# A change to a kernel

A Trainium2 kernel in raw Bass. Each change is traced through the code before it is run; then its result is given, and at the end why.

## The inputs

From the reference program:

~~~python
kernel_name = 'mk_adaln_d2_jaxref_r8_f7e1dc'
~~~

The reference program's inputs, by name, type and shape:

~~~text
L0_attn_hidden_states: float32 [2, 1024, 256]
L0_attn_in_proj_w: float32 [1024, 256]
L0_attn_conv_w: float32 [512, 4]
L0_attn_conv_b: float32 [512]
L0_attn_x_proj_w: float32 [48, 512]
L0_attn_dt_proj_w: float32 [512, 16]
L0_attn_dt_proj_b: float32 [512]
L0_attn_A_log: float32 [512, 16]
L0_attn_D: float32 [512]
L0_attn_out_proj_w: float32 [256, 512]
L0_ffn_router_w: float32 [8, 256]
L0_ffn_gate_w: float32 [8, 688, 256]
L0_ffn_up_w: float32 [8, 688, 256]
L0_ffn_down_w: float32 [8, 256, 688]
L0_c: float32 [2, 256]
L0_wmod: float32 [256, 1536]
L1_attn_Wq: float32 [3, 256, 256]
L1_attn_Wk: float32 [3, 256, 256]
L1_attn_Wv: float32 [3, 256, 256]
L1_attn_fc_w: float32 [256, 256]
L1_attn_fc_b: float32 [256]
L1_ffn_norm1_w: float32 [256]
L1_ffn_norm2_w: float32 [256]
L1_ffn_wq: float32 [256, 2048]
L1_ffn_wk: float32 [256, 512]
L1_ffn_wv: float32 [256, 512]
L1_ffn_wo: float32 [2048, 256]
L1_ffn_gate_w: float32 [256, 8]
L1_ffn_w1: float32 [8, 256, 512]
L1_ffn_w3: float32 [8, 256, 512]
L1_ffn_w2: float32 [8, 512, 256]
L1_c: float32 [2, 256]
L1_wmod: float32 [256, 1536]
~~~

## The kernel

This version passes the check below. Parts that the changes do not touch are left out, as marked.

~~~python
from contextlib import ExitStack, contextmanager
import numpy as np
import concourse.bass as bass
from concourse import mybir
P = 128
F32 = mybir.dt.float32
BF16 = mybir.dt.bfloat16
F32R = mybir.dt.float32r
I32 = mybir.dt.int32
U32 = mybir.dt.uint32
ALU = mybir.AluOpType
ACT = mybir.ActivationFunctionType
AX_X = mybir.AxisListType.X
B, L, D = 2, 1024, 256
NT = B * L // P
TB = L // P
KC = D // P
EPS = 1e-5
DI, NS, DTR, DC = 512, 16, 16, 4
CD = DI // P
EXP = 8
SLOT_TILES = 2 * NT + EXP - 1
AH = 3
H, KV, HD = 16, 4, 128
REP = H // KV
SA, CA, GA, SB, CB, GB = range(6)
class Own:
    def __init__(self, eng, sem):
        self.eng, self.sem, self.base, self.n = eng, sem, 0, 0
    def mark(self, ins):
        ins.then_inc(self.sem, 1)
        self.n += 1
    def wait(self):
        self.eng.wait_ge(self.sem, self.base + self.n)
# ... lines 35 to 38 left out
    def turn(self, i, count, per):
        base, n = self.base, self.n
        self.base, self.n = base + n + i * per, 0
        yield
        assert self.n == per, self.n
        self.base, self.n = base, n + count * per
def ds(i, n=1):
    return bass.ds(i, n)
# ... lines 47 to 49 left out
def flat(ap):
    return ap.rearrange("p a b -> p (a b)")
def dve_rstd(dve, own, src, nrm, g, turn, rms):
    st, mean, var, sd, rstd, t = nrm
# ... lines 54 to 65 left out
    dve.tensor_scalar(var[:, :], var[:, :], EPS, None, ALU.add).then_inc(g.s_var, 1)
    dve.wait_ge(g.s_sd, g.norms + turn)
# ... lines 68 to 72 left out
def act_sqrt(act, nrm, g, turn):
    st, mean, var, sd, rstd, t = nrm
    act.wait_ge(g.s_var, g.norms + turn)
    act.activation(sd[:, :], var[:, :], ACT.Sqrt).then_inc(g.s_sd, 1)
# ... lines 77 to 79 left out
def over(ap, n):
    p, d = ap.shape
    return ap.rearrange("p (a d) -> p a d", a=1).to_broadcast([p, n, d])
def modvec(mod, b, which):
    return mod[:, ds(b), ds(which * D, D)].rearrange("p a d -> p (a d)")
def modulation(nc, g, layer, c_in, wmod, first=None):
    ctx = ExitStack()
    with ctx:
        sb = lambda n, s, d=F32: ctx.enter_context(nc.sbuf_tensor(f"m{layer}_{n}", s, d))
        sem = lambda n: ctx.enter_context(nc.semaphore(f"m{layer}_{n}"))
        cT, sc, w = sb("cT", [P, KC, B]), sb("sc", [P, KC, B]), sb("w", [P, KC, 6 * D])
# ... lines 91 to 96 stand in the diff
        @block.sync
        def _(sp):
            with nc.allow_non_contiguous_dma(reason="256 values"):
                for b in range(B):
                    for k in range(KC):
                        sp.dma_start(cT[:, k, b:b + 1], c_in[b, k * P:(k + 1) * P].rearrange("(p a) -> p a", a=1)).then_inc(s_in, 16)
            sp.dma_start(w[:, :, :], wmod.rearrange("(k p) n -> p k n", p=P)).then_inc(s_in, 16)
            if first is not None:
                n = first(sp, g.s_io)
                sp.wait_ge(g.s_io, 16 * n)
# ... lines 107 to 114 stand in the diff
            act.activation(sc[:, :, :], cT[:, :, :], ACT.Silu).then_inc(s_silu, 1)
            act_sqrt(act, g.nrm, g, 1)
            for b in range(B):
                act.wait_ge(s_mm, layer * B + b + 1)
                act.activation(mod[:, b, :], ps[:, 4 * b:4 * b + 3, :].rearrange("p a n -> p (a n)"),
                               ACT.Copy).then_inc(s_raw, 1)
        @block.tensor
        def _(pe):
            pe.wait_ge(s_silu, layer + 1)
# ... lines 124 to 130 left out
        def _(dve):
# ... lines 132 to 135 left out
            dve.wait_ge(s_raw, (layer + 1) * B)
# ... lines 137 to 142 left out
            own(dve.tensor_scalar(size[:, :, :, :], size[:, :, :, :], 0.25, None, ALU.max))
            for b in range(B):
                own(dve.scalar_tensor_tensor(v[:, b, 2:6:3, :], sign[:, b, :, :], 1.0, size[:, b, :, :],
                                             ALU.subtract, ALU.mult))
    g.norms += 1
def mamba(nc, g, w_in, conv_w, conv_b, xproj, dtw, dtb, a_log, dskip, w_out):
# ... lines 149 to 410 stand in the diff
    def __call__(self, shape, dtype=F32):
        n = 1
        for s in shape:
            n *= s
        words = n // 2 if dtype == BF16 else n
        v = self.ap[:, self.at:self.at + words]
# ... lines 417 to 431 left out
def moe(nc, g, layer, F, router, gate_w, up_w, down_w, hs=None, norm_w=None, out=None):
    ctx = ExitStack()
    with ctx:
        sb = lambda n, s, d=F32: ctx.enter_context(nc.sbuf_tensor(f"e{layer}_{n}", s, d))
        sem = lambda n: g.moe_sems[n]
        x, mod, ps, ident = g.x, g.mod, g.ps, g.ident
# ... lines 438 to 440 left out
        NF = len(FCH)
        FULL = F // P
        HALF = NF // 2
        S = SLOT_TILES
        W = D + EXP
        RING = 4
# ... lines 447 to 450 left out
        xn = sb("xn", [P, NT, W])
        nrm = norm_buffers(sb, f"e{layer}_n")
# ... lines 453 to 462 left out
        xT, hT = c([2, KC * P]), c([2, NF * P])
# ... lines 464 to 471 left out
        cmpt, idv, id1, pad = c([S, EXP - 1]), c([2, S]), c([S]), c([S])
# ... lines 473 to 490 left out
        res = scr.rearrange("p (a b) -> p a b", a=NT)
        rows = nc.dram_tensor(f"e{layer}_rows", [ROWS + P, W], F32, kind="Internal").ap()
        acc = nc.dram_tensor(f"e{layer}_acc", [ROWS + P, D], F32, kind="Internal").ap()
        s_in, s_acc, s_rows, s_pad = sem("in"), sem("acc"), sem("rows"), sem("pad")
        s_w = [sem(f"w{e}") for e in range(EXP)]
        s_own, s_nrm, s_xn, s_wt = sem("own"), sem("nrm"), sem("xn"), sem("wt")
        s_cols, s_modT, s_res = sem("cols"), sem("modT"), sem("res")
# ... lines 498 to 505 stand in the diff
        NIN = 2 + (norm_w is not None)
        WPER = 16 * (3 + (FULL < NF))
        @block.sync
        def _(sp):
            sp.dma_start(cst[:, :], g.d["moec"]).then_inc(s_in, 16)
            sp.dma_start(rw[:, :, :], router.rearrange("(k p) e -> p k e", p=P)).then_inc(s_in, 16)
            if norm_w is not None:
                sp.dma_start(nwb[:, :], norm_w.rearrange("(a n) -> a n", a=1).to_broadcast([P, D])).then_inc(s_in, 16)
# ... lines 514 to 523 left out
            if hs is None:
                sp.wait_ge(s_xn, 1)
            else:
                sp.wait_ge(s_nrm, NG)
            sp.dma_start(rows[0:ROWS, 0:D].rearrange("(j p) d -> p j d", p=P), xn[:, :, 0:D]).then_inc(s_rows, 16)
            sp.wait_ge(s_wt, 1)
            with nc.allow_non_contiguous_dma(reason="8 weights of a token"):
                sp.dma_start(rows[0:ROWS, D:W].rearrange("(j p) d -> p j d", p=P), xn[:, :, D:W]).then_inc(s_rows, 16)
# ... lines 532 to 544 left out
        def _(pool):
            if hs is not None:
                for b in range(B):
# ... lines 548 to 551 left out
                    ins = pool.tensor_tensor(x[:, v, :], x[:, v, :], res[:, v, :], ALU.add)
# ... lines 553 to 572 left out
        def _(act):
            act_sqrt(act, nrm, g, 1)
            for r in range(NG):
# ... lines 576 to 580 left out
                for k in range(KC):
                    if hs is None:
                        q = (r // (NG // B)) * 2 * KC + k
                        ins = act.activation(xTg[:, r % 2, k, :], ps[:, 2 * (r % 2) + k, :], ACT.Identity,
# ... lines 585 to 625 left out
            def turn(r):
                if r >= 2:
                    pe.wait_ge(s_xT, r - 1)
                pe.wait_ge(s_nrm, r + 1)
                for k in range(KC):
                    for t in range(4):
                        tr = pe.transpose(ps[:, 2 * (r % 2) + k, t * P:(t + 1) * P],
                                          xn[:, 4 * r + t, k * P:(k + 1) * P], ident[:, :])
                tr.then_inc(s_tr, 1)
# ... lines 635 to 853 left out
def attn1(nc, g, wq, wk, wv, fc_w, fc_b):
    ctx = ExitStack()
    with ctx:
        sb = lambda n, s, d=F32: ctx.enter_context(nc.sbuf_tensor(f"a1_{n}", s, d))
        sem = lambda n: ctx.enter_context(nc.semaphore(f"a1_{n}"))
        x, mod, ps, ident = g.x, g.mod, g.ps, g.ident
# ... lines 860 to 862 left out
        nrm = g.nrm
        HI, LO = 0, 1
        THREE = ((HI, HI), (HI, LO), (LO, HI))
        hT = [sb("hT" + half, [P, KC, L], F32R) for half in ("hi", "lo")]
# ... lines 867 to 870 left out
        xn = flat(e[:, :, :]).rearrange("p (a b) -> p a b", a=TB)
        aT = e
        LAG = 2
        RING = LAG + 1
# ... lines 875 to 879 left out
        s_in, s_own, s_xn = sem("in"), sem("own"), sem("xn")
        s_tr, s_hT, s_hl = sem("tr"), sem("hT"), sem("hl")
# ... lines 882 to 886 left out
        s_aT, s_res = sem("aT"), sem("res")
# ... lines 888 to 891 left out
        def pair(i):
            return flat(ps[:, 2 * i:2 * i + 2, :])
# ... lines 894 to 954 left out
            def values(b, h, m):
                at = (b * AH + h) * TB + m
                q = (h * TB + m) % RING
                pe.wait_ge(s_vs, at + 1)
                pe.wait_ge(s_el, at + 1)
                for c in range(KC):
                    for t in range(2):
                        for x_, y_ in THREE:
                            mm = pe.matmul(ps[:, 4 + 2 * c + t, :], vh[x_][:, q, c * P:(c + 1) * P], eh[y_][:, q, t * 512:(t + 1) * 512],
                                           start=(h == 0 and m == 0 and x_ == y_), stop=(h == AH - 1 and m == TB - 1 and x_ == LO))
                mm.then_inc(s_av, 1)
# ... lines 966 to 1099 left out
def attn2(nc, g, hs, norm_w, wq, wk, wv, wo):
    ctx = ExitStack()
    with ctx:
        sb = lambda n, s, d=F32: ctx.enter_context(nc.sbuf_tensor(f"a2_{n}", s, d))
        sem = lambda n: ctx.enter_context(nc.semaphore(f"a2_{n}"))
        x, mod, ps, ident = g.x, g.mod, g.ps, g.ident
        SCALE = 1.0 / float(np.sqrt(HD))
        nrm = norm_buffers(sb, "a2_n")
# ... lines 1108 to 1115 left out
        hT, wh, qT, kT, v, eT = ([
            sb(n + half, shape, F32R) for half in ("hi", "lo")] for n, shape in (
            ("hT", [P, KC, L]), ("wh", [P, KC, WC]), ("qT", [P, REP, L]), ("kT", [P, L]), ("v", [P, TB, HD]), ("eT", [P, 3, REP * P])))
        THREE = ((HI, HI), (HI, LO), (LO, HI))
        e = sb("e", [P, 2, REP, L])
        xn = e[:, 1, 0:2, :].rearrange("p a (b d) -> p (a b) d", d=D)
# ... lines 1122 to 1132 left out
        def pair(i, w=L, p=slice(0, P)):
            return flat(ps[p, 2 * i:2 * i + 2, :])[:, 0:w]
# ... lines 1135 to 1163 left out
        steps = sequence()
# ... lines 1165 to 1174 left out
        bank = {x: (4, 5, 7)[r % 3] for r, x in enumerate(ring)}
# ... lines 1176 to 1238 left out
                        dve.tensor_tensor(eT[LO][:, k % 3, :], ps[:, bank["turn", i, j], :], eT[HI][:, k % 3, :].bitcast(F32),
                                          ALU.subtract).then_inc(s["eTlow"], 1)
# ... lines 1241 to 1363 left out
        def _(pe):
            pe.wait_ge(s["cst"], 1)
            with pe.Fori(0, B) as b:
# ... lines 1367 to 1398 left out
                def body(kv, follows):
# ... lines 1400 to 1402 left out
                    def scores(i, h):
# ... lines 1404 to 1411 left out
                        for t in range(-(-w // 512)):
                            c0, c1 = t * 512, min(w, t * 512 + 512)
                            last = c1 == w
# ... lines 1415 to 1430 left out
                    for what, i, j in steps:
# ... lines 1432 to 1442 left out
                        elif what == "turn":
# ... lines 1444 to 1447 left out
                            for h in range(REP):
                                tr = pe.transpose(ps[:, bank[what, i, j], h * P:(h + 1) * P], e[:, i % 2, h, j * P:(j + 1) * P], ident[:, :])
# ... lines 1450 to 1471 left out
def program(nc, d, out):
    g = Shared()
    ctx = ExitStack()
    with ctx:
        g.x = ctx.enter_context(nc.sbuf_tensor("x", [P, NT, D], F32))
        g.mod = ctx.enter_context(nc.sbuf_tensor("mod", [P, B, 6 * D], F32))
        g.ident = ctx.enter_context(nc.sbuf_tensor("ident", [P, P], F32))
        g.ps = ctx.enter_context(nc.psum_tensor("ps", [P, 8, 512], F32))
        g.s_var, g.s_sd = (ctx.enter_context(nc.semaphore(n)) for n in ("var", "sd"))
# ... lines 1481 to 1489 stand in the diff
            return 2
        modulation(nc, g, 0, d["c0"], d["wmod0"], first)
        mamba(nc, g, d["w_in"], d["conv_w"], d["conv_b"], d["xproj"], d["dtw"], d["dtb"], d["a_log"], d["dskip"], d["w_out"])
        moe(nc, g, 0, 688, d["router0"], d["g0"], d["u0"], d["d0"])
        modulation(nc, g, 1, d["c1"], d["wmod1"])
        attn1(nc, g, d["q1"], d["k1"], d["v1"], d["fcw"], d["fcb"])
        hsctx = ExitStack()
        with hsctx:
            hs = hsctx.enter_context(nc.sbuf_tensor("hs", [P, NT, D], F32))
            attn2(nc, g, hs, d["n1"], d["wq"], d["wk"], d["wv"], d["wo"])
            moe(nc, g, 1, 512, d["router1"], d["g1"], d["u1"], d["d1"], hs, d["n2"], out)
def kernel(**inputs):
    import concourse.bacc as _bacc
    from concourse.bass_utils import run_bass_kernel_spmd as _run
    a = {k: np.asarray(v) for k, v in inputs.items()}
# ... lines 1505 to 1517 stand in the diff
    k = np.arange
    row16 = (k(NT) * P).astype(np.float32)
    row16[0] = -1
    wide = lambda v: T(np.broadcast_to(v.reshape(1, -1).astype(np.float32), (P, v.size)))
    freq = np.float32(1.0) / np.power(np.float32(1e6), k(0, HD, 2, dtype=np.float32) / np.float32(HD))
    ang = (k(L, dtype=np.float32)[:, None] * freq[None, :]).T
# ... lines 1524 to 1548 left out
~~~

## The check

Each version is built for the chip and then run in the instruction-level simulator with its race detector on. The run must end, and the outputs must be finite and agree with the reference within bounds. A version can fail by a data race, a semaphore race, a deadlock, NaN or inf, wrong values, a read of memory that it has not written, or a refusal by the build. The simulator fills memory that was never written with NaN and refuses most reads of bytes that still belong to an earlier tile.

## Change 1, to the kernel above

~~~diff
--- before.py
+++ after.py
@@ -91,6 +91,8 @@
         sign, size = sb("sign", [P, B, 2, D]), sb("size", [P, B, 2, D])
         s_in, s_silu, s_mm, s_raw = g.mod_sems
         s_own = sem("own")
+        if layer == 0:
+            g.spent.append(s_own)
         LOADED = 16 * (B * KC + 1)
         mod, ps = g.mod, g.ps
         block = ctx.enter_context(nc.Block())
@@ -107,8 +109,8 @@
         if layer == 1:
             @block.gpsimd
             def _(pool):
-                for sem_of_layer_0 in g.moe_sems.values():
-                    pool.sem_clear(sem_of_layer_0)
+                for spent in g.spent:
+                    pool.sem_clear(spent)
         @block.scalar
         def _(act):
             act.wait_ge(s_in, (layer + 1) * LOADED)
@@ -149,262 +151,415 @@
     ctx = ExitStack()
     with ctx:
         sb = lambda n, s, d=F32: ctx.enter_context(nc.sbuf_tensor(f"mb_{n}", s, d))
-        sem = lambda n: ctx.enter_context(nc.semaphore(f"mb_{n}"))
-        x, mod, ps, ident = g.x, g.mod, g.ps, g.ident
-        win = sb("win", [P, KC, 2 * DI])
-        wx = sb("wx", [P, CD, 2 * NS + DTR])
-        wdt = sb("wdt", [DTR, DI])
-        wout = sb("wout", [P, CD, D])
+        x, mod, ps, ident, nrm = g.x, g.mod, g.ps, g.ident, g.nrm
+        def sem(n):
+            s = ctx.enter_context(nc.semaphore(f"mb_{n}"))
+            g.spent.append(s)
+            return s
+        st, mean, var, sd, rstd, t_unused = nrm
+        BK = B * CD
+        NIT = BK * NS
+        bb, dg = sb("bb", [P, NS, L]), sb("dg", [P, NS, L])
+        ud = sb("ud", [P, 2, 2, L])
+        xz, h, dbx, hts = sb("xz", [P, 2, L]), sb("h", [P, 2, L]), sb("dbx", [P, 2, L]), sb("hts", [P, 2, L])
         cw, cb, db, dsk = sb("cw", [P, CD, DC]), sb("cb", [P, CD]), sb("db", [P, CD]), sb("dsk", [P, CD])
         am = sb("am", [P, CD, NS])
-        sel, sel_f = sb("sel", [96, 32], BF16), sb("sel_f", [96, 32])
-        nrm = g.nrm
-        xp = sb("xp", [P, CD, L + DC - 1])
-        z, xa, u = sb("z", [P, CD, L]), sb("xa", [P, CD, L]), sb("u", [P, CD, L])
-        bb = sb("bb", [P, NS, L])
+        ct = sb("ct", [P, B, TB * NS])
         xn = bb[:, 0:2, :].rearrange("p a (t d) -> p (a t) d", d=D)
-        hT = bb[:, 2:4, :]
-        xc = bb[:, 4:8, :]
-        relu_v = bb[:, 4:8, :]
-        abs_v = bb[:, 8:12, :]
-        rest = bb[0:32, 15, :]
-        xdt = sb("xdt", [DTR, L])
-        mid = sb("mid", [32, L], BF16)
-        parts = sb("parts", [96, L], BF16)
-        dbx, h = sb("dbx", [P, 2, L]), sb("h", [P, 2, L])
-        s_in = sem("in")
-        s_own = sem("own")
-        s_sel = sem("sel")
-        s_pad = sem("pad")
-        s_am = sem("am")
-        s_xn = sem("xn")
-        s_tr, s_hT = sem("tr"), sem("hT")
-        s_ip = sem("ip")
-        s_xp, s_z = sem("xp"), sem("z")
-        s_tap, s_conv, s_xa = sem("tap"), sem("conv"), sem("xa")
-        s_xd, s_parts = sem("xd"), sem("parts")
-        s_dt = sem("dt")
-        s_abs, s_exp, s_log, s_u = sem("abs"), sem("exp"), sem("log"), sem("u")
-        s_bps = sem("bps")
-        s_bb = [sem("bb_even"), sem("bb_odd")]
-        HALF = NS // 2
-        s_c, s_da, s_dbx = sem("c"), sem("da"), sem("dbx")
-        s_g, s_y, s_gated = sem("g"), sem("y"), sem("gated")
-        s_op, s_res = sem("op"), sem("res")
+        hT = [bb[:, 2:4, :], bb[:, 4:6, :]]
+        win = bb[:, 6:8, :]
+        xa = [bb[:, 8:12, :], bb[:, 12:16, :]]
+        dtv, abs_v = bb[:, 0:4, :], bb[:, 4:8, :]
+        words = ud[:, :, :, :].rearrange("p a b l -> p (a b l)")
+        XPW = L + DC - 1
+        xp = words[:, 0:2 * XPW].rearrange("p (a l) -> p a l", a=2)
+        wx = words[:, 2 * L + 64:2 * L + 64 + CD * 80].rearrange("p (k n) -> p k n", k=CD)
+        wdt = words[0:DTR, 3 * L:3 * L + DI]
+        xc, zr, ur, dgr = h[:, :, :], xz[:, :, :], dbx[:, :, :], h[:, :, :]
+        xd = [hts[0:80, 0, :], hts[0:80, 1, :]]
+        gt = [[bb[:, k, :] for k in range(CD)], [bb[:, 4 + k, :] for k in range(CD - 1)] + [xz[:, 0, :]]]
+        wout = bb[:, 7, :].rearrange("p (k n) -> p k n", k=CD)
+        tmp = h[:, 0, 0:2 * D].rearrange("p (a d) -> p a d", a=2)
+        dram = lambda n, s: nc.dram_tensor(f"mb_{n}", s, F32, kind="Internal").ap()
+        d_u, d_dt, d_xa, d_z, d_g = (dram(n, [BK, P, L]) for n in ("du", "ddt", "dxa", "dz", "dgat"))
+        d_b, d_dg = dram("db_rows", [B, NS, L]), dram("ddiag", [NS, P, L])
+        s_in, s_win, s_own, s_am, s_pad = sem("in"), sem("win"), sem("own"), sem("am"), sem("pad")
+        s_xn, s_tr, s_ip, s_ev = sem("xn"), sem("tr"), sem("ip"), sem("ev")
+        s_tap, s_conv, s_xa, s_z = sem("tap"), sem("conv"), sem("xa"), sem("z")
+        s_dbl, s_xd, s_ctp, s_ct, s_dg = sem("dbl"), sem("xd"), sem("ctp"), sem("ct"), sem("dg")
+        s_dt, s_abs, s_exp, s_log, s_sp, s_u = sem("dt"), sem("abs"), sem("exp"), sem("log"), sem("sp"), sem("u")
+        s_zout, s_uout = [sem("zout0"), sem("zout1")], [sem("uout0"), sem("uout1")]
+        s_xaout, s_dtout, s_bout = sem("xaout"), [sem("dtout0"), sem("dtout1")], sem("bout")
+        s_dgout = g.dgout_sems
+        s_ud, s_xz, s_gout = [sem("ud0"), sem("ud1")], sem("xz"), sem("gout")
+        s_bb, s_dgin = [sem(f"bb{q}") for q in range(NS // 2)], [sem(f"dgin{q}") for q in range(NS // 2)]
+        s_da, s_dbx, s_h, s_tp, s_ht, s_y = sem("da"), sem("dbx"), sem("h"), sem("tp"), sem("ht"), sem("y")
+        s_skip, s_gated, s_gin, s_op, s_res = sem("skip"), sem("gated"), sem("gin"), sem("op"), sem("res")
         block = ctx.enter_context(nc.Block())
         def pair(i):
             return flat(ps[:, 2 * i:2 * i + 2, :])
         @block.sync
         def _(sp):
-            loads = [(win[:, :, :], w_in.rearrange("(k p) n -> p k n", p=P)),
-                     (wx[:, :, :], xproj.rearrange("(k p) n -> p k n", p=P)),
-                     (wdt[:, :], dtw), (wout[:, :, :], w_out.rearrange("(k p) n -> p k n", p=P)),
-                     (cw[:, :, :], conv_w.rearrange("(k p) n -> p k n", p=P)),
-                     (cb[:, :], conv_b), (db[:, :], dtb), (dsk[:, :], dskip),
-                     (am[:, :, :], a_log.rearrange("(k p) n -> p k n", p=P)), (sel_f[:, :], g.sel_dram)]
+            sp.dma_start(win, w_in.rearrange("(k p) n -> p k n", p=P)).then_inc(s_win, 16)
+            loads = [(cw[:, :, :], conv_w.rearrange("(k p) n -> p k n", p=P)), (cb[:, :], conv_b), (db[:, :], dtb),
+                     (dsk[:, :], dskip), (am[:, :, :], a_log.rearrange("(k p) n -> p k n", p=P)),
+                     (wx, xproj.rearrange("(k p) n -> p k n", p=P)), (wdt, dtw)]
             for dst, src in loads:
                 sp.dma_start(dst, src).then_inc(s_in, 16)
-            sp.wait_ge(s_in, 16 * len(loads))
-        LOADED = 160
+            def spill_z(b, k):
+                sp.wait_ge(s_z, 2 * (b * CD + k) + 2)
+                sp.dma_start(d_z[b * CD + k], zr[:, k % 2, :]).then_inc(s_zout[k % 2], 16)
+            def spill_xa(b, k):
+                sp.wait_ge(s_xa, b * CD + k + 1)
+                sp.dma_start(d_xa[b * CD + k], xa[b][:, k, :]).then_inc(s_xaout, 16)
+            for k in range(CD):
+                spill_z(0, k)
+            for k in range(CD):
+                spill_xa(0, k)
+            for k in range(CD):
+                spill_z(1, k)
+            for k in range(CD):
+                spill_xa(1, k)
+            for b in range(B):
+                sp.wait_ge(s_xd, b + 1)
+                sp.dma_start(d_b[b], xd[b][64:80, :]).then_inc(s_bout, 16)
+            for b in range(B):
+                for k in range(CD):
+                    sp.wait_ge(s_sp, b * CD + k + 1)
+                    sp.dma_start(d_dt[b * CD + k], dtv[:, k, :]).then_inc(s_dtout[b], 16)
+                    sp.wait_ge(s_u, b * CD + k + 1)
+                    sp.dma_start(d_u[b * CD + k], ur[:, k % 2, :]).then_inc(s_uout[k % 2], 16)
+            def load_ud(kk):
+                if kk >= 2:
+                    sp.wait_ge(s_dbx, (kk - 1) * NS)
+                    sp.wait_ge(s_da, (kk - 1) * NS)
+                sp.dma_start(ud[:, kk % 2, 0, :], d_u[kk]).then_inc(s_ud[kk % 2], 16)
+                sp.dma_start(ud[:, kk % 2, 1, :], d_dt[kk]).then_inc(s_ud[kk % 2], 16)
+            def load_xz(kk):
+                if kk > 0:
+                    sp.wait_ge(s_gated, kk)
+                    sp.dma_start(d_g[kk - 1], xz[:, 0, :]).then_inc(s_gout, 16)
+                    sp.wait_ge(s_gout, 16 * kk)
+                sp.dma_start(xz[:, 0, :], d_xa[kk]).then_inc(s_xz, 16)
+                sp.dma_start(xz[:, 1, :], d_z[kk]).then_inc(s_xz, 16)
+            def load_rows(b, q):
+                if b > 0:
+                    sp.wait_ge(s_dbx, (b * CD - 1) * NS + 2 * q + 2)
+                with nc.allow_non_contiguous_dma(reason="one row for all partitions"):
+                    sp.dma_start(bb[:, 2 * q:2 * q + 2, :], d_b[b, 2 * q:2 * q + 2, :].rearrange(
+                        "(a n) l -> a n l", a=1).to_broadcast([P, 2, L])).then_inc(s_bb[q], 16)
+            def load_diag(b, q):
+                sp.wait_ge(s_y, (b * CD - 1) * NS + 2 * q + 2)
+                sp.dma_start(dg[:, 2 * q:2 * q + 2, :], d_dg[2 * q:2 * q + 2].rearrange("n p l -> p n l")).then_inc(s_dgin[q], 16)
+            for q in range(2):
+                sp.wait_ge(s_dtout[q], 16 * CD)
+                sp.wait_ge(s_uout[q], 16 * CD)
+                sp.wait_ge(s_zout[q], 16 * CD)
+            sp.wait_ge(s_xaout, 16 * BK)
+            sp.wait_ge(s_bout, 16 * B)
+            load_ud(0)
+            for q in range(NS // 2):
+                load_rows(0, q)
+            load_ud(1)
+            load_xz(0)
+            for q in range(2):
+                sp.wait_ge(s_dgout[q], 16 * NS // 2)
+            for kk in range(1, BK):
+                if kk + 1 < BK:
+                    load_ud(kk + 1)
+                if kk == CD:
+                    for q in range(NS // 2):
+                        load_rows(1, q)
+                        load_diag(1, q)
+                load_xz(kk)
+            last = (BK - 1) * NS
+            sp.wait_ge(s_dbx, last + 8)
+            sp.dma_start(wout, w_out.rearrange("(k p) n -> p k n", p=P)).then_inc(s_gin, 16)
+            for b in range(B):
+                for k in range(CD - b):
+                    sp.dma_start(gt[b][k], d_g[b * CD + k]).then_inc(s_gin, 16)
+            sp.wait_ge(s_gin, 16 * BK)
         @block.vector
         def _(dve):
             own = Own(dve, s_own)
-            for primed in (s_g, s_gated, s_res):
-                dve.sem_inc(primed, 1)
             dve.memset(xp[:, :, 0:DC - 1], 0.0).then_inc(s_pad, 1)
-            with dve.Fori(0, B) as b, own.turn(b, B, TB + 1 + CD * 2 + 4 + CD + CD * (NS + 1) + TB):
-                st, mean, var, sd, rstd, t = nrm
+            def normalised(b):
+                if b > 0:
+                    dve.wait_ge(s_tr, 4 * b)
                 for j in range(TB):
                     c = b * TB + j
-                    own.mark(dve.tensor_scalar(xn[:, j, :], flat(x[:, ds(c), :]), mean[:, ds(c)], rstd[:, ds(c)],
+                    own.mark(dve.tensor_scalar(xn[:, j, :], x[:, c, :], mean[:, c:c + 1], rstd[:, c:c + 1],
                                                ALU.subtract, ALU.mult))
                 own.wait()
-                own(dve.tensor_tensor(xn, xn, over(modvec(mod, b, CA), TB), ALU.mult))
-                dve.tensor_tensor(xn, xn, over(modvec(mod, b, SA), TB), ALU.add).then_inc(s_xn, 1)
+                own(dve.tensor_tensor(xn, xn, over(mod[:, b, CA * D:(CA + 1) * D], TB), ALU.mult))
+                dve.tensor_tensor(xn, xn, over(mod[:, b, SA * D:(SA + 1) * D], TB), ALU.add).then_inc(s_xn, 1)
+            def conv(b):
                 for k in range(CD):
                     dve.wait_ge(s_tap, b * CD + k + 1)
                     for tap in range(DC - 1):
-                        ins = dve.scalar_tensor_tensor(xc[:, k, :], xp[:, k, tap:tap + L], cw[:, k, tap:tap + 1],
-                                                       xc[:, k, :], ALU.mult, ALU.add)
+                        ins = dve.scalar_tensor_tensor(xc[:, k % 2, :], xp[:, k % 2, tap:tap + L], cw[:, k, tap:tap + 1],
+                                                       xc[:, k % 2, :], ALU.mult, ALU.add)
                         if tap < DC - 2:
                             own(ins)
                         else:
                             ins.then_inc(s_conv, 1)
-                dve.wait_ge(s_xd, b + 1)
-                bc = flat(ps[0:32, 0:2, :])
-                own.mark(dve.tensor_copy(xdt[:, :], flat(ps[32:48, 0:2, :])))
-                own(dve.tensor_copy(parts[0:32, :], bc))
-                own(dve.tensor_tensor(rest, bc, parts[0:32, :], ALU.subtract))
-                own(dve.tensor_copy(mid[:, :], rest))
-                dve.tensor_copy(parts[32:64, :], mid[:, :])
-                dve.tensor_tensor(parts[64:96, :], rest, mid[:, :], ALU.subtract).then_inc(s_parts, 1)
+            def split_xd(b):
+                dve.wait_ge(s_dbl, b + 1)
+                dve.tensor_copy(xd[b], flat(ps[0:80, 2 * b:2 * b + 2, :])).then_inc(s_xd, 1)
+            def columns(b):
+                dve.wait_ge(s_ctp, b + 1)
+                dve.tensor_copy(ct[:, b, :], ps[:, 2 * b, 0:TB * NS]).then_inc(s_ct, 1)
+            def steps(b):
                 for k in range(CD):
-                    dve.wait_ge(s_log, b * CD + k + 1)
-                    own(dve.tensor_tensor(xp[:, k, DC - 1:], relu_v[:, k, :], abs_v[:, k, :], ALU.add))
-                    dve.tensor_tensor(u[:, k, :], xp[:, k, DC - 1:], xa[:, k, :], ALU.mult).then_inc(s_u, 1)
-                for n in range(1, NS, 2):
-                    dve.wait_ge(s_bps, b * NS + n + 1)
-                    dve.tensor_copy(bb[:, n, :], pair(n % 4)).then_inc(s_bb[1], 1)
-                with dve.Fori(0, CD) as k, own.turn(k, CD, NS + 1):
-                    for n in range(NS):
-                        at = (b * CD + k) * NS + n
-                        dve.wait_ge(s_da, at + 1)
-                        dve.wait_ge(s_dbx, at + 1)
-                        if n >= 2:
-                            dve.wait_ge(s_y, at - 1)
-                        own.mark(dve.tensor_tensor_scan(h[:, n % 2, :], pair(2 + n % 2), dbx[:, n % 2, :], 0.0,
-                                                        ALU.mult, ALU.add))
-                        own.wait()
-                        for t in range(2):
-                            dve.wait_ge(s_c, 2 * at + t + 1)
-                            ht = h[:, n % 2, t * 512:(t + 1) * 512]
-                            dve.tensor_tensor(ht, ht, ps[:, t, :], ALU.mult).then_inc(s_g, 1)
-                    dve.wait_ge(s_y, (b * CD + k) * NS + NS)
-                    dve.wait_ge(s_z, b * 8 + 8)
-                    xk = flat(xa[:, ds(k), :])
-                    own(dve.scalar_tensor_tensor(xk, xk, dsk[:, ds(k)], pair(1), ALU.mult, ALU.add))
-                    dve.tensor_tensor(xk, xk, flat(z[:, ds(k), :]), ALU.mult).then_inc(s_gated, 1)
-                for j in range(TB):
-                    dve.wait_ge(s_op, b * TB + j + 1)
-                    if j:
-                        dve.wait_ge(s_res, 1 + b * TB + j)
-                    xj = flat(x[:, ds(b * TB + j), :])
-                    own(dve.tensor_tensor(h[:, 0, 0:D], ps[:, j, 0:D], modvec(mod, b, GA), ALU.mult))
-                    dve.tensor_tensor(xj, xj, h[:, 0, 0:D], ALU.add).then_inc(s_res, 1)
-                dve.wait_ge(s_res, 1 + b * TB + TB)
+                    i = b * CD + k
+                    dve.wait_ge(s_log, i + 1)
+                    own(dve.tensor_tensor(dtv[:, k, :], dtv[:, k, :], abs_v[:, k, :], ALU.add))
+                    dve.sem_inc(s_sp, 1)
+                    if i >= 2:
+                        dve.wait_ge(s_uout[k % 2], 16 * (i // 2))
+                    dve.tensor_tensor(ur[:, k % 2, :], dtv[:, k, :], xa[b][:, k, :], ALU.mult).then_inc(s_u, 1)
+            normalised(0)
+            normalised(1)
+            conv(0)
+            conv(1)
+            split_xd(0)
+            split_xd(1)
+            columns(0)
+            steps(0)
+            columns(1)
+            steps(1)
+            def gate(kk):
+                dve.wait_ge(s_y, (kk + 1) * NS)
+                dve.wait_ge(s_xz, 32 * (kk + 1))
+                dve.scalar_tensor_tensor(xz[:, 0, :], xz[:, 0, :], dsk[:, kk % CD:kk % CD + 1], pair(3), ALU.mult,
+                                         ALU.add).then_inc(s_skip, 1)
+                dve.wait_ge(s_skip, kk + 1)
+                dve.tensor_tensor(xz[:, 0, :], xz[:, 0, :], xz[:, 1, :], ALU.mult).then_inc(s_gated, 1)
+            for at in range(NIT):
+                kk, n = at // NS, at % NS
+                dve.wait_ge(s_da, at + 1)
+                dve.wait_ge(s_dbx, at + 1)
+                if at >= 2:
+                    dve.wait_ge(s_tp, 2 * (at - 1))
+                dve.tensor_tensor_scan(h[:, at % 2, :], pair(at % 2), dbx[:, at % 2, :], 0.0, ALU.mult, ALU.add).then_inc(s_h, 1)
+                if n == 1 and kk > 0:
+                    gate(kk - 1)
+            gate(BK - 1)
+            dve.wait_ge(s_tp, 2 * NIT)
+            for j in range(NT):
+                dve.wait_ge(s_op, j + 1)
+                if j >= 2:
+                    dve.wait_ge(s_res, j - 1)
+                own(dve.tensor_tensor(tmp[:, j % 2, :], ps[:, j % 8, 0:D], mod[:, j // TB, GA * D:(GA + 1) * D], ALU.mult))
+                dve.tensor_tensor(x[:, j, :], x[:, j, :], tmp[:, j % 2, :], ALU.add).then_inc(s_res, 1)
         @block.scalar
         def _(act):
-            act.wait_ge(s_in, LOADED)
-            act.activation(sel[:, :], sel_f[:, :], ACT.Copy).then_inc(s_sel, 1)
+            act.wait_ge(s_in, 16 * 7)
             act.activation(am[:, :, :], am[:, :, :], ACT.Exp).then_inc(s_am, 1)
             act.wait_ge(s_am, 1)
             act.activation(am[:, :, :], am[:, :, :], ACT.Copy, scale=-1.0).then_inc(s_am, 1)
-            act.wait_ge(s_am, 2)
             act.wait_ge(s_pad, 1)
-            with act.Fori(0, B) as b:
+            def rows_of(b):
                 for q in range(4):
-                    act.wait_ge(s_tr, b * 4 + q + 1)
-                    act.activation(hT[:, q // 2, (q % 2) * 512:(q % 2) * 512 + 512], ps[:, q, :], ACT.Copy).then_inc(s_hT, 1)
+                    act.wait_ge(s_tr, 4 * b + q + 1)
+                    act.activation(hT[b][:, q // 2, (q % 2) * 512:(q % 2) * 512 + 512], ps[:, (b * 20 + q) % 8, :],
+                                   ACT.Copy).then_inc(s_ev, 1)
+            def activated(b, k):
+                act.wait_ge(s_conv, b * CD + k + 1)
+                act.activation(xa[b][:, k, :], xc[:, k % 2, :], ACT.Silu).then_inc(s_xa, 1)
+            def projected(b):
                 for e in range(16):
+                    bank = (b * 20 + 4 + e) % 8
                     act.wait_ge(s_ip, b * 16 + e + 1)
                     c, t = e // 2, e % 2
                     if c < CD:
-                        act.activation(xp[:, c, DC - 1 + t * 512:DC - 1 + (t + 1) * 512], ps[:, e % 8, :],
-                                       ACT.Copy).then_inc(s_xp, 1)
+                        if t == 0 and b * CD + c >= 2:
+                            act.wait_ge(s_conv, b * CD + c - 1)
+                        act.activation(xp[:, c % 2, DC - 1 + t * 512:DC - 1 + (t + 1) * 512], ps[:, bank, :], ACT.Copy).then_inc(s_ev, 1)
+                        if t == 1:
+                            if b * CD + c >= 2:
+                                act.wait_ge(s_xa, b * CD + c - 1)
+                            act.wait_ge(s_ev, b * 20 + 4 + e + 1)
+                            act.activation(xc[:, c % 2, :], xp[:, c % 2, DC - 1:], ACT.Identity, bias=cb[:, c:c + 1],
+                                           scale=cw[:, c, DC - 1:DC]).then_inc(s_tap, 1)
+                            if c >= 1:
+                                activated(b, c - 1)
                     else:
-                        act.activation(z[:, c - CD, t * 512:(t + 1) * 512], ps[:, e % 8, :], ACT.Silu).then_inc(s_z, 1)
-                    if c < CD and t:
-                        act.wait_ge(s_xp, b * 8 + e + 1)
-                        act.activation(xc[:, c, :], xp[:, c, DC - 1:], ACT.Identity, bias=cb[:, c:c + 1],
-                                       scale=cw[:, c, DC - 1:DC]).then_inc(s_tap, 1)
-                for k in range(CD):
-                    act.wait_ge(s_conv, b * CD + k + 1)
-                    act.activation(xa[:, k, :], xc[:, k, :], ACT.Silu).then_inc(s_xa, 1)
+                        k = c - CD
+                        if e == 2 * CD:
+                            activated(b, CD - 1)
+                        if t == 0 and b * CD + k >= 2:
+                            act.wait_ge(s_zout[k % 2], 16 * ((b * CD + k) // 2))
+                        act.activation(zr[:, k % 2, t * 512:(t + 1) * 512], ps[:, bank, :], ACT.Silu).then_inc(s_ev, 1)
+                        act.wait_ge(s_ev, b * 20 + 4 + e + 1)
+                        act.sem_inc(s_z, 1)
+            rows_of(0)
+            projected(0)
+            rows_of(1)
+            projected(1)
+            act.wait_ge(s_xd, B)
+            for b in range(B):
+                if b > 0:
+                    act.wait_ge(s_dtout[b - 1], 16 * CD)
                 for k in range(CD):
                     act.wait_ge(s_dt, b * CD + k + 1)
-                    act.activation(relu_v[:, k, :], pair(1 + k % 2), ACT.Relu, bias=db[:, k:k + 1])
-                    act.activation(abs_v[:, k, :], pair(1 + k % 2), ACT.Abs, bias=db[:, k:k + 1]).then_inc(s_abs, 1)
+                    if b > 0:
+                        act.wait_ge(s_u, (b - 1) * CD + k + 1)
+                    act.activation(dtv[:, k, :], pair(2 + k % 2), ACT.Relu, bias=db[:, k:k + 1])
+                    if b > 0:
+                        act.wait_ge(s_sp, (b - 1) * CD + k + 1)
+                    act.activation(abs_v[:, k, :], pair(2 + k % 2), ACT.Abs, bias=db[:, k:k + 1]).then_inc(s_abs, 1)
                 for k in range(CD):
                     act.wait_ge(s_abs, b * CD + k + 1)
                     act.activation(abs_v[:, k, :], abs_v[:, k, :], ACT.Exp, scale=-1.0).then_inc(s_exp, 1)
                 for k in range(CD):
                     act.wait_ge(s_exp, b * CD + k + 1)
                     act.activation(abs_v[:, k, :], abs_v[:, k, :], ACT.Ln, bias=1.0).then_inc(s_log, 1)
-                act.wait_ge(s_u, b * CD + CD)
-                for n in range(0, NS, 2):
-                    act.wait_ge(s_bps, b * NS + n + 1)
-                    act.activation(bb[:, n, :], pair(n % 4), ACT.Copy).then_inc(s_bb[0], 1)
-                for half in s_bb:
-                    act.wait_ge(half, (b + 1) * HALF)
-                with act.Fori(0, CD) as k:
-                    act.wait_ge(s_gated, 1 + b * CD + k)
-                    for n in range(NS):
-                        at = (b * CD + k) * NS + n
-                        if n >= 2:
-                            act.wait_ge(s_g, 1 + 2 * (at - 1))
-                        act.activation(pair(2 + n % 2), flat(xp[:, ds(k), DC - 1:]), ACT.Exp,
-                                       scale=flat(am[:, ds(k), n:n + 1])).then_inc(s_da, 1)
+            act.wait_ge(s_am, 2)
+            act.wait_ge(s_ctp, B)
+            act.wait_ge(s_ct, B)
+            def decay(at):
+                kk, n = at // NS, at % NS
+                if n == 0:
+                    act.wait_ge(s_ud[kk % 2], 32 * (kk // 2 + 1))
+                if at >= 2:
+                    act.wait_ge(s_h, at - 1)
+                act.activation(pair(at % 2), ud[:, kk % 2, 1, :], ACT.Exp, scale=am[:, kk % CD, n:n + 1]).then_inc(s_da, 1)
+            decay(0)
+            decay(1)
+            for at in range(NIT):
+                for half in range(2):
+                    act.wait_ge(s_tp, 2 * at + half + 1)
+                    if at >= 2:
+                        act.wait_ge(s_y, at - 1)
+                    act.activation(hts[:, at % 2, half * 512:(half + 1) * 512], ps[:, 4 + half, :], ACT.Copy).then_inc(s_ht, 1)
+                if at + 2 < NIT:
+                    decay(at + 2)
         @block.gpsimd
         def _(pool):
-            with pool.Fori(0, B) as b:
-                for k in range(CD):
-                    pool.wait_ge(s_gated, 1 + b * CD + k)
-                    for n in range(NS):
-                        at = (b * CD + k) * NS + n
-                        pool.wait_ge(s_bb[n % 2], b * HALF + n // 2 + 1)
-                        if n >= 2:
-                            pool.wait_ge(s_g, 1 + 2 * (at - 1))
-                        pool.tensor_tensor(dbx[:, n % 2, :], u[:, k, :], bb[:, n, :], ALU.mult).then_inc(s_dbx, 1)
+            def diagonals(b, n, dst):
+                for q in range(TB):
+                    ins = pool.tensor_scalar(dst[:, q * P:(q + 1) * P], ident[:, :], ct[:, b, q * NS + n:q * NS + n + 1], 1.0,
+                                             ALU.mult, ALU.mult)
+                ins.then_inc(s_dg, 1)
+            pool.wait_ge(s_ct, 1)
+            for n in range(NS):
+                diagonals(0, n, dg[:, n, :])
+            pool.wait_ge(s_ct, 2)
+            pool.wait_ge(s_xa, BK)
+            for n in range(NS):
+                if n >= 2:
+                    pool.wait_ge(s_dgout[n % 2], 16 * (n // 2))
+                diagonals(1, n, dgr[:, n % 2, :])
+                pool.wait_ge(s_dg, NS + n + 1)
+                pool.dma_start(d_dg[n], dgr[:, n % 2, :]).then_inc(s_dgout[n % 2], 16)
+            for q in range(2):
+                pool.wait_ge(s_uout[q], 16 * CD)
+                pool.wait_ge(s_dgout[q], 16 * NS // 2)
+            for at in range(NIT):
+                kk, n = at // NS, at % NS
+                if n == 0:
+                    pool.wait_ge(s_ud[kk % 2], 32 * (kk // 2 + 1))
+                if kk % CD == 0 and n % 2 == 0:
+                    pool.wait_ge(s_bb[n // 2], 16 * (kk // CD + 1))
+                if at >= 2:
+                    pool.wait_ge(s_h, at - 1)
+                pool.tensor_tensor(dbx[:, at % 2, :], ud[:, kk % 2, 0, :], bb[:, n, :], ALU.mult).then_inc(s_dbx, 1)
         @block.tensor
         def _(pe):
-            pe.wait_ge(s_in, LOADED)
-            pe.wait_ge(s_sel, 1)
-            with pe.Fori(0, B) as b:
+            def turned(b):
                 pe.wait_ge(s_xn, b + 1)
-                pe.wait_ge(s_res, 1 + b * TB)
                 for q in range(4):
+                    ticket = b * 20 + q
+                    if ticket >= 8:
+                        pe.wait_ge(s_ev, ticket - 7)
                     for j in range(4):
-                        tr = pe.transpose(ps[:, q, j * P:(j + 1) * P],
+                        tr = pe.transpose(ps[:, ticket % 8, j * P:(j + 1) * P],
                                           xn[:, 4 * (q % 2) + j, (q // 2) * P:(q // 2 + 1) * P], ident[:, :])
                     tr.then_inc(s_tr, 1)
-                pe.wait_ge(s_hT, b * 4 + 4)
+            def projected(b):
+                pe.wait_ge(s_win, 16)
+                pe.wait_ge(s_ev, b * 20 + 4)
                 for e in range(16):
-                    if e >= 8:
-                        pe.wait_ge(s_xp, b * 8 + e - 7)
+                    ticket = b * 20 + 4 + e
+                    if ticket >= 8:
+                        pe.wait_ge(s_ev, ticket - 7)
                     c, t = e // 2, e % 2
                     for k in range(KC):
-                        mm = pe.matmul(ps[:, e % 8, :], win[:, k, c * P:(c + 1) * P], hT[:, k, t * 512:(t + 1) * 512],
+                        mm = pe.matmul(ps[:, ticket % 8, :], win[:, k, c * P:(c + 1) * P], hT[b][:, k, t * 512:(t + 1) * 512],
                                        start=(k == 0), stop=(k == KC - 1))
                     mm.then_inc(s_ip, 1)
-                pe.wait_ge(s_z, b * 8 + 8)
+            def narrow(b):
                 for k in range(CD):
                     pe.wait_ge(s_xa, b * CD + k + 1)
                     for t in range(2):
-                        mm = pe.matmul(ps[0:48, t, :], wx[:, k, :], xa[:, k, t * 512:(t + 1) * 512],
+                        mm = pe.matmul(ps[0:80, 2 * b + t, :], wx[:, k, :], xa[b][:, k, t * 512:(t + 1) * 512],
                                        start=(k == 0), stop=(k == CD - 1))
-                mm.then_inc(s_xd, 1)
-                pe.wait_ge(s_parts, b + 1)
+                mm.then_inc(s_dbl, 1)
+            def columns(b):
+                pe.wait_ge(s_xd, b + 1)
+                for q in range(TB):
+                    tr = pe.transpose(ps[:, 2 * b, q * NS:(q + 1) * NS], xd[b][32:48, q * P:(q + 1) * P], ident[32:48, 32:48])
+                tr.then_inc(s_ctp, 1)
+            def steps(b):
                 for k in range(CD):
-                    if k >= 2:
+                    if b * CD + k >= 2:
                         pe.wait_ge(s_abs, b * CD + k - 1)
                     for t in range(2):
-                        mm = pe.matmul(ps[:, 2 + 2 * (k % 2) + t, :], wdt[:, k * P:(k + 1) * P],
-                                       xdt[:, t * 512:(t + 1) * 512], start=True, stop=True)
+                        mm = pe.matmul(ps[:, 4 + 2 * (k % 2) + t, :], wdt[:, k * P:(k + 1) * P],
+                                       xd[b][0:DTR, t * 512:(t + 1) * 512], start=True, stop=True)
                     mm.then_inc(s_dt, 1)
-                pe.wait_ge(s_abs, b * CD + CD)
-                for n in range(NS):
-                    if n >= 4:
-                        pe.wait_ge(s_bb[n % 2], b * HALF + n // 2 - 1)
-                    for t in range(2):
-                        mm = pe.matmul(ps[:, 2 * (n % 4) + t, :], sel[:, n:n + 1].to_broadcast([96, P]),
-                                       parts[:, t * 512:(t + 1) * 512], start=True, stop=True)
-                    mm.then_inc(s_bps, 1)
-                with pe.Fori(0, CD) as k:
-                    for half in s_bb:
-                        pe.wait_ge(half, (b + 1) * HALF)
-                    def c_row(n, t, at):
-                        pe.wait_ge(s_g, 1 + 2 * at + (t + 1 if n else 0))
-                        pe.matmul(ps[:, t, :], sel[:, NS + n:NS + n + 1].to_broadcast([96, P]),
-                                  parts[:, t * 512:(t + 1) * 512], start=True, stop=True).then_inc(s_c, 1)
-                    for t in range(2):
-                        c_row(0, t, (b * CD + k) * NS)
-                    pe.wait_ge(s_gated, 1 + b * CD + k)
-                    for n in range(NS):
-                        at = (b * CD + k) * NS + n
-                        for t in range(2):
-                            if n + 1 < NS:
-                                c_row(n + 1, t, at)
-                            else:
-                                pe.wait_ge(s_g, 1 + 2 * at + t + 1)
-                            mm = pe.matmul(ps[:, 2 + t, :], ident[:, :], h[:, n % 2, t * 512:(t + 1) * 512],
-                                           start=(n == 0), stop=(n == NS - 1))
-                        mm.then_inc(s_y, 1)
-                pe.wait_ge(s_gated, 1 + b * CD + CD)
-                for j in range(TB):
-                    for k in range(CD):
-                        mm = pe.matmul(ps[:, j, 0:D], xa[:, k, j * P:(j + 1) * P], wout[:, k, :],
-                                       start=(k == 0), stop=(k == CD - 1))
-                    mm.then_inc(s_op, 1)
+            turned(0)
+            projected(0)
+            turned(1)
+            projected(1)
+            pe.wait_ge(s_in, 16 * 7)
+            pe.wait_ge(s_ev, 40)
+            for b in range(B):
+                narrow(b)
+            for b in range(B):
+                columns(b)
+                steps(b)
+            pe.wait_ge(s_abs, BK)
+            def turn_state(at):
+                pe.wait_ge(s_h, at + 1)
+                for half in range(2):
+                    if at >= 1:
+                        pe.wait_ge(s_ht, 2 * (at - 1) + half + 1)
+                    for q in range(4):
+                        c = (4 * half + q) * P
+                        tr = pe.transpose(ps[:, 4 + half, q * P:(q + 1) * P], h[:, at % 2, c:c + P], ident[:, :])
+                    tr.then_inc(s_tp, 1)
+            def sum_state(at):
+                kk, n = at // NS, at % NS
+                if n == 0 and kk > 0:
+                    pe.wait_ge(s_skip, kk)
+                if kk == 0 and n == 0:
+                    pe.wait_ge(s_dg, NS)
+                if kk == CD and n % 2 == 0:
+                    pe.wait_ge(s_dgin[n // 2], 16)
+                for half in range(2):
+                    pe.wait_ge(s_ht, 2 * at + half + 1)
+                    for q in range(4):
+                        c = (4 * half + q) * P
+                        mm = pe.matmul(ps[:, 6 + half, q * P:(q + 1) * P], hts[:, at % 2, c:c + P], dg[:, n, c:c + P],
+                                       start=(n == 0 and q == 0), stop=(n == NS - 1), skip_group_check=True)
+                mm.then_inc(s_y, 1)
+            for at in range(NIT):
+                turn_state(at)
+                if at > 0:
+                    sum_state(at - 1)
+            sum_state(NIT - 1)
+            pe.wait_ge(s_gin, 16 * BK)
+            pe.wait_ge(s_gated, BK)
+            for j in range(NT):
+                if j >= 8:
+                    pe.wait_ge(s_res, j - 7)
+                b = j // TB
+                for k in range(CD):
+                    mm = pe.matmul(ps[:, j % 8, 0:D], gt[b][k][:, (j % TB) * P:(j % TB + 1) * P], wout[:, k, :],
+                                   start=(k == 0), stop=(k == CD - 1))
+                mm.then_inc(s_op, 1)
 class Carve:
     def __init__(self, ap):
         self.ap, self.at = ap, 0
@@ -498,8 +653,7 @@
         s_tr, s_xT, s_lg, s_lgT, s_bt = sem("tr"), sem("xT"), sem("lg"), sem("lgT"), sem("bt")
         s_exd, s_ex, s_m, s_rank = sem("exd"), sem("ex"), sem("m"), sem("rank")
         s_oht, s_v0, s_ohs, s_id, s_ids, s_texp = sem("oht"), sem("v0"), sem("ohs"), sem("id"), sem("ids"), sem("texp")
-        s_xin = [ctx.enter_context(nc.semaphore(f"e{layer}_xin{r}")) for r in range(RING)]
-        s_add = ctx.enter_context(nc.semaphore(f"e{layer}_add"))
+        *s_xin, s_add = g.pool_sems[layer]
         s_xtp, s_xts, s_ws, s_gu, s_sg, s_h = sem("xtp"), sem("xts"), sem("ws"), sem("gu"), sem("sg"), sem("h")
         s_thp, s_hts, s_y, s_ys, s_end = sem("thp"), sem("hts"), sem("y"), sem("ys"), sem("end")
         block = ctx.enter_context(nc.Block())
@@ -1481,9 +1635,12 @@
         g.s_io = ctx.enter_context(nc.semaphore("io"))
         g.mod_sems = [ctx.enter_context(nc.semaphore(f"mod_{n}")) for n in ("in", "silu", "mm", "raw")]
         g.moe_sems = {n: ctx.enter_context(nc.semaphore(f"moe_{n}")) for n in MOE_SEMS}
+        g.dgout_sems = [ctx.enter_context(nc.semaphore(f"mb_dgout{q}")) for q in range(2)]
+        g.pool_sems = [[ctx.enter_context(nc.semaphore(f"e{l}_{n}")) for n in ("xin0", "xin1", "xin2", "xin3", "add")] for l in range(2)]
+        g.spent = list(g.moe_sems.values())
         g.norms = 0
         g.nrm = norm_buffers(lambda n, s: ctx.enter_context(nc.sbuf_tensor(n, s, F32)), "n")
-        g.sel_dram, g.d = d["sel"], d
+        g.d = d
         def first(sp, s):
             sp.dma_start(g.x[:, :, :], d["hidden"].rearrange("(j p) d -> p j d", p=P)).then_inc(s, 16)
             sp.dma_start(g.ident[:, :], d["ident"]).then_inc(s, 16)
@@ -1505,13 +1662,13 @@
     T = np.ascontiguousarray
     chunked = lambda v: T(v.reshape(CD, P).T)
     xp = a["L0_attn_x_proj_w"]
+    pad16 = np.zeros((16, DI), np.float32)
     host = {
         "hidden": T(a["L0_attn_hidden_states"].reshape(B * L, D)),
         "ident": np.eye(P, dtype=np.float32),
-        "sel": np.tile(np.eye(32, dtype=np.float32), (3, 1)),
         "c0": T(a["L0_c"]), "wmod0": T(a["L0_wmod"]), "c1": T(a["L1_c"]), "wmod1": T(a["L1_wmod"]),
         "w_in": T(a["L0_attn_in_proj_w"].T), "conv_w": T(a["L0_attn_conv_w"]), "conv_b": chunked(a["L0_attn_conv_b"]),
-        "xproj": T(np.concatenate([xp[DTR:], xp[:DTR]], 0).T), "dtw": T(a["L0_attn_dt_proj_w"].T),
+        "xproj": T(np.concatenate([xp[:DTR], pad16, xp[DTR + NS:], pad16, xp[DTR:DTR + NS]], 0).T), "dtw": T(a["L0_attn_dt_proj_w"].T),
         "dtb": chunked(a["L0_attn_dt_proj_b"]), "a_log": T(a["L0_attn_A_log"]), "dskip": chunked(a["L0_attn_D"]),
         "w_out": T(a["L0_attn_out_proj_w"].T),
     }
~~~

### Trace

1. Hunks in order.
   - modulation: the layer 0 `s_own` joins `g.spent`.
   - modulation, layer 1: Pool clears `g.spent` instead of only `moe_sems`.
   - mamba: full rewrite. New SBUF tensors are `dg, ud, xz, hts, ct`, with many overlays. DRAM spills are `d_u, d_dt, d_xa, d_z, d_g, d_b, d_dg`. All eight banks and about 63 semaphores are used, with unrolled loops.
   - moe: `*s_xin, s_add = g.pool_sems[layer]`.
   - program: `dgout_sems`, `pool_sems`, `spent`; `sel` is gone.
   - host: `xproj` becomes 80 columns (dt 0-15, pad, C 32-47, pad, B 64-79).

2. SBUF bytes per partition:
   - `bb` 65536, `dg` 65536, `ud` 16384, and four of 8192 = 32768, giving 180224.
   - `ct` 1024, `x` 16384, `mod` 12288, `ident` 512, giving 210432.
   - `cw, cb, db, dsk, am` 64+48+256 = 368, giving 210800.
   - The Trainium skill's SBUF page gives about 208 KiB usable, so about 2,000 remain for `norm_buffers`. Its body is left out. Statistics for 16 tiles (16·6·4 = 384, plus several of 64) fit, and even a 1024-byte scratch fits. This stays a small risk.

3. Semaphores: mamba 63, global 7, moe 45, dgout 2, pool 10, m0 1 = 128, below the 256 on the core, of which some are reserved. Could a clear in layer 1 hit the live `m1_own` if it takes a freed number? The passing kernel never cleared `m0_own` or the mamba semaphores, yet started later ones from zero. That does not fit immediate dirty reuse. The allocator is unseen, so this cannot be settled by a line. The clears sit in a later Block than all layer 0 uses. DMA increments of mamba are all waited: `s_gout` 112, `s_gin` 128, `s_bb`, `s_dgin`, `s_xz`.

4. Overlays in `ud` (4096 words): `xp` 0..2053, `wx` 2112..2431, `wdt` 3072..3583, all disjoint. `win` is `bb` rows 6-7, `xn` 0-1, `hT` 2-5, `xa` 8-15. `dtv` 0-3 and `abs_v` 4-7 are first written after `s_dt`, which follows all projections on PE. The loads number seven and both waits say `16 * 7`. Each read of `wx`, `wdt` and `win` has its wait.

5. Projection ring. Tickets are 0-3 and 4-19 for b=0, then 20-23 and 24-39. PE waits `s_ev >= ticket - 7`: ticket 8 waits 1 and ticket 39 waits 32. ACT evacuates in the same order, so bank ticket-8 is free. ACT before the tap waits `b*20+4+e+1`, its exact count. For chunk 2 it waits `s_conv >= 1` before overwriting `xp[0]` and `s_xa >= 1` before `xc[0]`. DVE does `normalised(1)` before `conv(0)` and needs only `s_tr >= 4`, so no cycle forms.

6. Spills. z chunk i=2 waits `s_zout[0] >= 16` and i=7 waits `s_zout[1] >= 48`. The next DMA on each semaphore is issued only after that, so just one is in flight. `s_z` rises by two per chunk and SP waits `2*i+2`. SP's order z0, xa0, z1, xa1 is satisfiable: ACT needs z(0,2) out before z(1,0). The totals of 64 per parity match `16 * CD`.

7. Narrow and columns. `narrow` puts M=80 in banks 2b, 2b+1 after `s_ev` 40. Is the transpose `xd[b][32:48, ...]` with `ident[32:48, 32:48]` legal? Both operands start at partition 32, an allowed row position, and the output is [128,16]. It writes bank 2b after `s_xd >= b+1`. The neighbouring `steps` matmuls from row tile 0 go to banks 4-7, so these different row tiles do not share a bank. DVE reads columns after `s_ctp`.

8. dt phase. PE for i=2 waits `s_abs >= 1` before reusing banks 4-5. For b=1, ACT waits `s_dtout[0] >= 64`, `s_u` and `s_sp` before overwriting `dtv` and `abs_v`. `ur` waits `s_uout`. `own(...)` precedes `dve.sem_inc(s_sp, 1)`, so that increment follows completion, given that the omitted `__call__` marks and waits as elsewhere.

9. Pool. `diagonals(1, ...)` writes `h` after `s_xa >= BK`, so all `xc` readers are done. For n=2 it waits `s_dgout[0] >= 16` and for n=15 `s_dgout[1] >= 112`; the end needs 128. Scans overwrite `h` only after `s_dbx`, which Pool raises after both `s_dgout` waits. `hts` is overwritten by ACT after `s_tp`, whose chain goes through `s_ud`; SP issued that after waiting `s_bout` and the rest.

10. Scan loop, at=2: decay waits `s_h >= 1`, Pool waits `s_h >= 1`, scan waits `s_tp >= 2`, and the `hts[0]` write waits `s_y >= 1`. Each names the user two steps back. Banks: 0-3 decay, 4-5 transposes, 6-7 sum. `start=(n == 0 and q == 0)` clears the bank's bits once, and q=1..3 find them clear and overwrite. By the Trainium skill's PSUM page this is the sound idiom for groups in one bank with disjoint columns. `hts^T @ diag(C)` gives h·C in channel-by-time form.

11. Middle trip, kk=3 to 4. `load_ud(5)` waits 64 on `s_dbx` and `s_da`. Decay 64 and Pool 64 use `load_ud(4)`, already issued. `load_rows(1,0)` waits 50, then `load_diag(1,0)` waits `s_y >= 50`. Could `load_diag(1,7)`, needing `s_y >= 64`, lock? sum(63) follows turn(64), which needs scan 64, which needs only rows q=0, issued earlier. It proceeds. gate(3) at at=65 needs `s_xz` 128, issued in trip 3. sum(64) waits `s_skip >= 4`, raised by that gate.

12. `xz`: the DMA of `d_g[kk-1]` is waited through `s_gout` before the reload, and gate waits 32·(kk+1). `ud` parity loads are issued only after the previous pair was consumed, so neither semaphore mixes loads.

13. Tail. `s_dbx >= 120` frees rows 0-7. `wout` takes row 7, `gt` takes 0-3 and 4-6, and the last chunk stays in `xz[0]`. DMAs: 1+4+3 = 8, matching `16 * BK`. PE waits `s_gated >= 8`, which covers scans, sums and the gate reads of banks 6-7. `tmp` in `h` is written after `s_tp >= 256`. j=8 waits `s_res >= 1`.

14. Host order: `xp[DTR+NS:]` is C at 32-47 and `xp[DTR:DTR+NS]` is B at 64-79, matching `columns` and `d_b`. The dram declarations are left out and would follow the host dict.

15. No fault was found. The riskiest new access is the row and diagonal reload at kk=4, closed by `sp.wait_ge(s_y, (b * CD - 1) * NS + 2 * q + 2)` with its `s_dbx` twin. Residual doubt lies in semaphore reuse by the unseen allocator and the tight space. The forecast is a pass.

Verdict before the run: it passes the check (chance of passing: 77 in 100).

### Result

The version passed the check. It also gave the right result on a Trainium2 chip.

## Why change 1 passed

A near version failed with a data race:

~~~text
RaceCondition: Single-core race (core 0)
WRITE(mb_h) without proper synchronization with prior op READ(mb_h) that updates mb_dgout0 to 128, but this WRITE only waited on mb_dgout0 >= 112. The prior op is SDMA packets on SWDGE queue 0 (qPoolDynamic) engines 0,1,2,3,4,5,6,7,8,9,10,11,12,13,14,15 (#14 on engine 0).
Prior Instruction I-2679 :  PL DMACopy wait:S[mb_dg]>=31 out=[dt.float32@mb_ddiag_set+1835008:[[1024, 128], [1, 1024]]] in=[dt.float32@mb_h_set:[[2048, 128], [1, 1024]]] queue=qPoolDynamic mode=Copy oob_is_err=True cce_op=AluOpType.bypass single_packet=False ant_dge_precooked=False  update:S[mb_dgout0]+=16
[cut]
~~~

From that version to this one (the hunks that bear on the fault; 6 others are left out):

~~~diff
--- before.py
+++ after.py
@@ -451,4 +456,5 @@
             for q in range(2):
                 pool.wait_ge(s_uout[q], 16 * CD)
+                pool.wait_ge(s_dgout[q], 16 * NS // 2)
             for at in range(NIT):
                 kk, n = at // NS, at % NS
~~~

The place where the near version broke is `h`. The alias `dgr = h[:, :, :]` makes `h` the staging buffer for the diagonals that Pool sends to `d_dg`, and the scan loop then overwrites it. In the near version's message, output offset 1835008 equals 14·128·1024, so the prior DMA is `n = 14`, reading slot 0. Its wait `mb_dg >= 31` agrees with `NS + n + 1`. The 112 is Pool's own reuse wait for n=14, `16 * (n // 2)`. It covers the seven earlier even DMAs, not this one, whose increment brings the semaphore to 128.

The message does not name the writer. It is likely scan 0 into `h[:, 0, :]`, which is ordered behind Pool only through `s_dbx`. SP's own wait on `s_dgout` comes after `load_xz(0)` and holds back no early scan.

The added `pool.wait_ge(s_dgout[q], 16 * NS // 2)` makes Pool see 128 on both semaphores before the first `s_dbx` increment. The scan's `dve.wait_ge(s_dbx, at + 1)` carries that order to DVE. The full-count rule comes from the Trainium skill's DMA page: only the full increment means that the transfer is finished. Change 1 also moves and clears semaphores, and the message shows no fault from those.

The trace in hindsight. Step 9 decided it: "Scans overwrite `h` only after `s_dbx`, which Pool raises after both `s_dgout` waits", with "the end needs 128". That is exactly the order missing from the near version. 

Step 15 named the reload at kk=4 as the riskiest access. The passing run went through that place without a fault, whereas the near version broke at the staging buffer of step 9. Step 2 rested on the left-out `norm_buffers`, step 3 on the unseen allocator, and step 8 on the omitted `__call__`. The pass settles the space doubt for this build, and the pass and chip result show no harm from semaphore reuse in the runs made.

To carry over. When a buffer doubles as the source of a multi-slot DMA spill, check that its next user is ordered behind the final DMA of every slot. The reuse waits inside the spill loop stop one transfer short, here at 112 of 128.
